# A change to a kernel

A Trainium2 kernel in raw Bass. Each change is traced through the code before it is run; then its result is given, and at the end why.

## The inputs

From the reference program:

~~~python
kernel_name = 'mk_xattn_ffn_d1_seqx_r2_a8d380'
~~~

The reference program's inputs, by name, type and shape:

~~~text
x: float32 [2, 1024, 2048]
ctx_4096: float32 [2, 2048, 2048]
L0_xattn_x1_scale: float32 [1]
L0_xattn_x1_zp: float32 [1]
L0_xattn_x2_scale: float32 [1]
L0_xattn_x2_zp: float32 [1]
L0_ffn_gate: float32 [8, 16]
L0_ffn_kernel: float32 [2048, 2048]
L0_ffn_bias: float32 [2048]
L0_ffn_lora_A: float32 [16, 32, 2048]
L0_ffn_lora_B: float32 [16, 2048, 32]
L0_ffn_lora_A_shared: float32 [32, 2048]
L0_ffn_lora_B_shared: float32 [2048, 32]
~~~

## The kernel

This version passes the check below. Parts that the changes do not touch are left out, as marked.

~~~python
from contextlib import ExitStack
import concourse.bass as bass
from concourse import mybir
F32 = mybir.dt.float32
F16 = mybir.dt.float16
BF16 = mybir.dt.bfloat16
I32 = mybir.dt.int32
I16 = mybir.dt.int16
ALU = mybir.AluOpType
ACT = mybir.ActivationFunctionType
AX = mybir.AxisListType
RED = bass.bass_isa.ReduceOp
# ... lines 13 to 20 stand in the diff
P_SCALE = 2.0 ** -9
W_TOP = 2.0 ** 13
TINY = 2.0 ** -40
EXPONENT = 0x7F800000
def build(nc, x, ctx_in, par, w, bias, lora_a, lora_b, lora_as, lora_bs, out):
    NBATCH, TOK, D = x.shape
    KT = D // P
    TILES = TOK // P
    NW = 512
    NBLK = D // NW
    NG = 4
    GU = KT // NG
    NGATE = par.shape[1] - 4
    RANK = lora_bs.shape[0]
    NQ = lora_a.shape[2]
    GPB = NGATE // NBATCH
    GT = TOK // GPB
    TPG = GT // P
    RQ = RANK // NQ
    GQ = RQ * NGATE
    R2 = 2 * RANK
    ag_scratch = nc.dram_tensor("ag_scratch", (P, NGATE, KT, RANK), F32, kind="Internal").ap()
    a_scratch = nc.dram_tensor("a_scratch", (NGATE, P, KT, 2 * R2), F16, kind="Internal").ap()
# ... lines 44 to 48 left out
    out_v = out.rearrange("b (t p) (j n) -> b p t j n", p=P, n=NW)
    w_v = w
    ctx_v = ctx_in
    with ExitStack() as es:
        def sb(name, shape, dt):
            return es.enter_context(nc.sbuf_tensor(name, shape, dt))
        def sem(name):
            return es.enter_context(nc.semaphore(name))
        x2 = sb("x2", [P, TILES, D], F32)
        lhs = sb("lhs", [P, 2, KT, TOK], F16)
        ring = sb("ring", [P, NG, 2, GU, NW], F16)
        stage = sb("stage", [P, 2, GU, NW], F32)
        xn = sb("xn", [P, D], F32)
        hl = sb("hl", [P, 2, D], F16)
        ap_st = sb("ap_st", [P, D], F32)
        b_st = sb("b_st", [P, GPB, NW], F16)
        bias_sb = sb("bias_sb", [P, NW], F32)
        ones = sb("ones", [P, P], F16)
        pats_sb = sb("pats_sb", [P, 4 + NGATE + RQ + 3 * GQ], F32)
        stats = sb("stats", [P, 2, NBLK, 6], F32)
        sc = sb("sc", [P, 116], F32)
        psum = es.enter_context(nc.psum_tensor("psum", [P, 8, NW], F32))
        lhs_q = lhs[:, 0, :, :].bitcast(BF16)
        ring_q = ring[:, :, :, :, :].bitcast(BF16)
        hl_q = hl[:, :, :].bitcast(BF16)
        ring_i = ring[:, :, :, :, :].bitcast(I16)
        ring32 = ring[:, :, :, :, :].bitcast(F32)
        a_st = ap_st[:, 0:D // 2].bitcast(F16).rearrange("p (k m) -> p k m", k=KT)
        p_st = ap_st[:, D // 2:D].bitcast(F16).rearrange("p (g h t) -> p g h t", g=GPB, h=2)
# ... lines 78 to 84 stand in the diff
        KC = KT // NBLK
        def slot(c):
            return low[:, c * D:(c + 1) * D]
        def la_slot(c):
            return slot(c).rearrange("p (q i) -> p q i", q=NQ)
        lb_slot = la_slot
        halves = [v[:, h * D // 2:(h + 1) * D // 2] for v in (hl32, xn[:, :], ap_st[:, :]) for h in range(2)]
        PT = TILES // 2
        q_slots = [v.bitcast(BF16) for v in halves] + [ring_q[:, g, 1, :, :].rearrange("p u n -> p (u n)") for g in range(2)]
        q_ints = [v.bitcast(I16) for v in halves] + [ring_i[:, g, 1, :, :].rearrange("p u n -> p (u n)") for g in range(2)]
        spare_q = b_st[:, :, :].rearrange("p g n -> p (g n)").bitcast(BF16)
# ... lines 96 to 99 left out
        a_gates = slot(2).rearrange("p (g k r) -> p g k r", g=GPB, k=KT)
        a_f16 = slot(3).bitcast(F16).rearrange("p (n k m) -> p n k m", n=2, k=KT)
        bst32 = b_st[:, :, :].rearrange("p g n -> p (g n)").bitcast(F32)
        bsh = bst32[:, KT * RANK:2 * KT * RANK]
        ones_b = bias_sb[:, P:P + P // 2].bitcast(BF16)
        ident_b = bias_sb[:, P + P // 2:2 * P].bitcast(BF16)
        def turn_bank(h):
            return psum[:, PT + 2 * h:PT + 2 * h + 2, :].rearrange("p b (k i) -> p (b k) i", i=P)
        def turn_cols(t, h):
            return lhs_q[:, h * KT // 2:(h + 1) * KT // 2, t * P:(t + 1) * P]
        def ash(b):
            return (slot(0) if b else bst32)[:, 0:KT * RANK].rearrange("p (k r) -> p k r", k=KT)
        def w_first(g):
            return slot(g % 2)
        ident = bias_sb[:, 0:P]
# ... lines 115 to 121 left out
        (SP0, SP1, SP2, SP3, IS1, IS2, S12, SPARE, D2S, KD, T0, T1, MX_A, MX_W, MX_B, PW_A, PW_W, PW_B,
         SA, ISA, SS, RSTD, ROUND_BACK, VEPS, ROOT, D1, ONE) = [col(i) for i in range(27)]
# ... lines 124 to 129 left out
        def of_block(first, j):
            return sc[:, first + j:first + j + 1] if isinstance(j, int) else sc[:, bass.ds(j + first, 1)]
# ... lines 132 to 137 left out
        def pair_cols(first, p):
            return sc[:, first + 2 * (p % 2):first + 2 * (p % 2) + 2]
        def tile_col(first, t):
            return sc[:, first + t % 4:first + t % 4 + 1]
# ... lines 142 to 147 left out
        psum_full = sem("psum_full")
# ... lines 149 to 182 left out
        pats = sem("pats")
# ... lines 184 to 199 left out
        a_in = sem("a_in")
        red_in = sem("red_in")
        red_out = sem("red_out")
        a_dram = [sem("a_dram0"), sem("a_dram1")]
        peaks = sem("peaks")
        be_full = sem("be_full")
        bg_dram = [sem(f"bg_dram{n}") for n in range(NBLK)]
        scales = sem("scales")
        grouped = sem("grouped")
        folded = sem("folded")
        summed = sem("summed")
# ... lines 211 to 217 stand in the diff
        p_hi = sem("p_hi")
        p_ready = sem("p_ready")
        bias_in = sem("bias_in")
        biased = sem("biased")
        stored = sem("stored")
        MAXED = 2
        def x_uses(b):
            return NBLK * NG - (0 if b else 2)
        def first_use(b, maxed):
            return b * (x_uses(0) + NBLK * (NG + 2) + maxed * (NBLK - 1))
        def place1(b, j, g, maxed):
# ... lines 229 to 250 left out
        def blk(b, ph, j):
            return j + (b * 2 + ph) * NBLK
# ... lines 253 to 256 left out
        def ring_uses(b, ph, j):
            return blk(b, ph, j) * (NG - 1)
        def x_freed(b, j, g):
            return (ring_free, ring_uses(b, 0, j) + g + 1) if g < NG - 1 else (psum_full, (blk(b, 0, j) + 1) * TILES)
        CB = TILES - 1
# ... lines 262 to 273 left out
        def _(sp):
            for c in range(NBLK):
                sp.dma_start(x2[:, 0, c * NW:(c + 1) * NW], x_tile[0, 0][:, c * NW:(c + 1) * NW]).then_inc(x0_in[c], 16)
# ... lines 277 to 279 left out
            def turn_y(b, t):
# ... lines 281 to 283 left out
                if t == 0:
                    for n in range(2):
                        sp.wait_ge(a_dram[n], 16 * (b + 1) * (GPB // 2))
                sp.dma_start_transpose(lhs[:, 1, :, t * P:(t + 1) * P], hl[:, 1, :]).then_inc(turned[1], 16)
            def load_ctx(b, j, gs):
                for g in gs:
# ... lines 290 to 294 left out
                    elif b:
# ... lines 296 to 300 left out
            def load_gates(b):
# ... lines 302 to 308 left out
                sp.dma_start(a_gates, ag_scratch[:, b * GPB:(b + 1) * GPB, :, :]).then_inc(ag_in, 16)
# ... lines 310 to 317 left out
            for t in range(PT, TILES):
# ... lines 319 to 366 left out
            def w_block(b, j, gs=range(NG)):
                for g in gs:
# ... lines 369 to 372 left out
            def load_b(b, j, h):
                i = half_b(b, j, h)
                sp.wait_ge(converted, grp_b(b, j, h) - 1)
                g0 = b * GPB + 2 * h
                cols = bass.ds(j * NW, NW)
                for half in range(2):
# ... lines 379 to 381 left out
                    sp.dma_start(stage[p0 + RANK:p0 + R2, i % 2, 0:2, :],
                                 lora_bs[:, cols].unsqueeze(1).to_broadcast([RANK, 2, NW])).then_inc(stage_in[i % 2], 16)
            def load_a(b, g):
                n = b * GPB + g
# ... lines 386 to 388 left out
            for b in range(NBATCH):
# ... lines 390 to 404 left out
                for n in range(2):
                    sp.wait_ge(a_dram[n], 16 * (b + 1) * (GPB // 2))
# ... lines 407 to 434 left out
        def _(pool):
            def load_x(tiles):
                for t in tiles:
                    pool.dma_start(x2[:, t, :], x_tile[0, t]).then_inc(x_in[t], 16)
# ... lines 439 to 447 left out
            pool.memset(ident, 0.0).then_inc(pats, 1)
            pool.wait_ge(pats, 1)
            pool.affine_select(out=ident, in_=ident, compare_op=ALU.not_equal, fill=1.0, base=0,
                               pattern=[[-1, P]], channel_multiplier=1).then_inc(pats, 1)
            pool.memset(g_pad, 0.0).then_inc(pats, 1)
            pool.memset(NEG_HALF, -0.5).then_inc(pats, 1)
            pool.memset(ones_b[:, :], ONES).then_inc(pats, 1)
            pool.memset(ones[:, :], ONES).then_inc(pats, 1)
            pool.wait_ge(pats, 4)
# ... lines 457 to 474 left out
                pool.dma_start(ag_scratch[:, :, c * KC:(c + 1) * KC, :],
                               a_part[c].rearrange("p (g k r) -> p g k r", g=NGATE, k=KC)).then_inc(ag_dram[c], 16)
            def load_next_x(b, t):
                pool.wait_ge(q_rows, t + SUMS * b)
                pool.sem_inc(go, 1)
                pool.dma_start(xn[:, :], x_tile[b][bass.ds(t, 1), :, :].rearrange("a p d -> p (a d)")).then_inc(x_in[0], 16)
            def largest(n, src, dst):
                pool.wait_ge(red_in, n)
                pool.partition_all_reduce(dst, src, P, RED.max).then_inc(red_out, 1)
            def load_residual(b, j):
# ... lines 485 to 492 stand in the diff
                if reg:
                    pool.wait_ge(biased, bb * TILES)
                    pool.sem_inc(go, 1)
                else:
                    pool.wait_ge(psum_full, (blk(b, 0, NBLK - 1) + 1) * TILES)
                pool.dma_start(bias_sb[:, :], bias_row[:, bass.ds(j * NW, NW)].to_broadcast([P, NW])).then_inc(bias_in, 16)
                pool.wait_ge(bias_in, (bb + 1) * 16)
                for t in range(TILES):
                    if not reg:
                        pool.wait_ge(normed2, b * TILES + t + 1)
                    v = x2[:, t, bass.ds(j * NW, NW)]
                    pool.tensor_tensor(v, v, bias_sb[:, :], ALU.add).then_inc(biased, 1)
            def store(b, j, bk, tiles=range(TILES)):
                for t in tiles:
                    pool.wait_ge(evicted, bk * TILES + t + 1)
                    pool.sem_inc(go, 1)
                    pool.dma_start(out_v[b][:, t, bass.ds(j, 1), :].rearrange("p a n -> p (a n)"),
                                   x2[:, t, bass.ds(j * NW, NW)]).then_inc(stored, 16)
# ... lines 511 to 516 stand in the diff
                        pool.wait_ge(be_act, c + 1)
                        pool.wait_ge(be_dve, c + 1)
                        pool.dma_start(bg_rows[:, :, c * NW:(c + 1) * NW],
# ... lines 520 to 530 stand in the diff
                store(b, 0, blk(b, 1, 0))
                if b + 1 < NBATCH:
                    pool.wait_ge(y_lo, TILES * (b + 1))
                with pool.Fori(1, NBLK - 1) as j:
                    if b + 1 < NBATCH:
                        load_next_x(b + 1, LNB * (j - 1))
                    add_bias(b, j, j + blk2(b, 0), True)
                    if b + 1 < NBATCH:
                        for i in range(1, LNB):
                            load_next_x(b + 1, LNB * (j - 1) + i)
                    if b == 0:
                        pool.wait_ge(red_in, j + 4)
                        pool.sem_inc(go, 1)
                        pool.partition_all_reduce(PW_W, MX_W, P, RED.max).then_inc(red_out, 1)
                    store(b, j, j + blk(b, 1, 0))
# ... lines 546 to 554 left out
                for t in range(TILES):
                    pool.wait_ge(evicted, blk(b, 1, NBLK - 1) * TILES + t + 1)
                    pool.dma_start(out_v[b][:, t, NBLK - 1, :], x2[:, t, (NBLK - 1) * NW:D]).then_inc(stored, 16)
            pool.wait_ge(stored, 16 * NBATCH * NBLK * TILES)
        @block.scalar
        def _(act):
# ... lines 561 to 563 left out
            def relu_rows(t):
                act.wait_ge(normed, t + 1 if t < 2 else t // 2 + 2)
                act.activation(q_ints[t], x2[:, t, :], ACT.Relu, bias=tile_col(SHIFT1, t),
                               scale=tile_col(SCALE1, t)).then_inc(relued, 1)
            def turn_out(t, hs):
                for h in hs:
                    act.wait_ge(turn_full, 2 * t + h + 1)
                    act.activation(turn_cols(t, h), turn_bank(h), ACT.Copy).then_inc(turn_high if h else turn_low, 1)
# ... lines 572 to 577 left out
            def quantise_next(b, t, h, read):
# ... lines 579 to 581 left out
                act.activation(xn[:, :], xn[:, :], ACT.Relu, bias=Z1, scale=IS1).then_inc(relued, 1)
# ... lines 583 to 590 left out
            def split_hi(b, t):
                act.wait_ge(normed2, b * TILES + t + 1)
                if t == 0 and b == 0:
                    act.wait_ge(turn_full, 2 * PT)
# ... lines 595 to 598 left out
                act.activation(hl[:, 0, :], xn[:, :], ACT.Copy).then_inc(y_hi, 1)
            def conv_ctx(b, j, g, n_in):
# ... lines 601 to 606 left out
                elif b == 0 and j == 1:
                    act.wait_ge(q_turned[6 + g], 16)
                    act.wait_ge(dve_rows, 2 + g)
                act.activation(ring_i[:, g, j % 2, :, :], stage[:, i % 2, :, :], ACT.Relu, bias=Z2, scale=IS2).then_inc(act_conv, 1)
            def conv_head(g):
                act.wait_ge(head_in[g - 2], 16)
                act.activation(ring_i[:, g, 0, :, :].rearrange("p (h u) n -> p h (u n)", h=2), head_buf(g), ACT.Relu,
                               bias=Z2, scale=IS2).then_inc(head_act, 1)
            def conv_w(j, g, i, n_in, freed):
# ... lines 616 to 619 left out
                act.activation(ring[:, g, 0, :, :], stage[:, i % 2, :, :], ACT.Copy, scale=of_block(CW0, j)).then_inc(act_conv, 1)
            def conv_b(j, h, i, n_in, freed):
# ... lines 622 to 625 left out
                act.activation(b_st[:, 2 * h:2 * h + 2, :], stage[:, i % 2, 0:2, :], ACT.Copy, scale=of_block(CB0, j)).then_inc(act_conv, 1)
# ... lines 627 to 649 left out
            def ctx_block(b, j, gs=range(NG)):
                for g in gs:
                    conv_ctx(b, j, g, in_ctx(b, j, g))
            def w_groups(b, j, gs):
                for g in gs:
# ... lines 655 to 659 left out
            def b_groups(b, j):
                for h in range(2):
                    conv_b(j, h, half_b(b, j, h), in_b(b, j, h),
                           (psum_full, blk(b, 1, j) * TILES))
            def product_p(b, g):
                n = b * GPB + g
                bank = ax_bank[g]
                act.wait_ge(p_sum, n + 1)
                act.activation(p_st[:, g, 0, :], psum[:, bank, GT:2 * GT], ACT.Copy,
                               scale=P_SCALE).then_inc(p_hi, 1)
            def a_eff_out(k):
# ... lines 671 to 678 left out
                act.activation(a_part[c].rearrange("p (g k r) -> p g k r", g=NGATE, k=KC)[:, :, k % KC, :].rearrange(
                                   "p g (q r) -> p q r g", q=NQ),
                               psum[:, k % TILES, 0:NQ * GQ].rearrange("p (q r g) -> p q r g", q=NQ, g=NGATE),
                               ACT.Copy).then_inc(pa_act, 1)
            def shared_hi(b):
# ... lines 684 to 690 left out
                for n in range(2):
                    last = act.activation(a_f16[:, n, :, RANK:R2], ash(b), ACT.Copy, scale=SA)
                last.then_inc(a_hi, 1)
            def gate_hi(b, g):
                if g >= 2:
                    act.wait_ge(a_dram[g % 2], 16 * (b * (GPB // 2) + g // 2))
                act.activation(a_f16[:, g % 2, :, 0:RANK], a_gates[:, g, :, :], ACT.Copy, scale=SA).then_inc(a_hi, 1)
            def b_eff_out(c):
# ... lines 699 to 701 left out
                act.activation(b_part[c][:, 0:NW], psum[:, 2 * c, :], ACT.Copy).then_inc(be_act, 1)
# ... lines 703 to 711 left out
            relu_rows(2)
            relu_rows(3)
            turn_out(2, [0])
            conv_head(2)
            turn_out(3, [0])
            conv_head(3)
            for t in range(PT, TILES):
                relu_rows(t)
            for b in range(NBATCH):
                def column(j):
                    n = b * NBLK + j
# ... lines 723 to 729 stand in the diff
                def row_terms(first, last):
                    for t in range(TILES):
                        row_term(t, first, last)
                if b == 0:
                    act.wait_ge(gmat_in, 1)
                    column(0)
                    for t in range(SUMS):
                        sum_rows(t)
                    act.wait_ge(rows_ready, b + 1)
                    for t in range(TILES):
                        row_term(t, 0, 1)
# ... lines 741 to 809 left out
                if b + 1 < NBATCH:
                    for t in range(LNL, TILES):
                        quantise_next(b + 1, t, t % 2, turns1(b + 1, t % 2) - 32)
                    ctx_block(b + 1, 0)
        @block.tensor
        def _(pe):
            def bank_free(k, t):
                if not (isinstance(k, int) and k == 0):
                    pe.wait_ge(evicted, (k - 1) * TILES + t + 1)
            def group1(j, t, g):
# ... lines 820 to 827 stand in the diff
                    pe.wait_ge(head_conv, g - 1)
                else:
                    pe.wait_ge(converted, grp1(b, j, g) + 1)
            def column_sum(b, j):
                n = b * NBLK + j
                if n:
                    pe.wait_ge(summed, n)
# ... lines 835 to 840 stand in the diff
                    for g in range(NG):
                        for u in range(GU):
# ... lines 843 to 853 stand in the diff
                        pe.wait_ge(turned[t % 2], turns1(b, t))
                    else:
                        if t < PT:
                            pe.wait_ge(turn_low, t + 1)
                            pe.wait_ge(turn_high, t + 1)
# ... lines 859 to 864 stand in the diff
                pe.wait_ge(gmat_in, 1)
                pe.wait_ge(la_in[c], 16)
                for kk in range(KC):
                    bank = (c * KC + kk) % TILES
                    if c < 2:
                        pe.wait_ge(evicted, bank + 1)
                    else:
                        pe.wait_ge(pa_act, (c - 2) * KC + kk + 1)
                    for q in range(NQ):
                        last = pe.matmul(psum[:, bank, q * GQ:(q + 1) * GQ], la_slot(c)[:, q, kk * P:(kk + 1) * P], gmat,
                                         start=True, stop=True)
                    last.then_inc(pa_full, 1)
            def b_effective(n):
# ... lines 878 to 881 left out
                for h in range(2):
                    last = pe.matmul(psum[:, n, :], g_pad[:, (1 - h) * GQ:(3 - h) * GQ], lb_slot(c)[:, 2 * (n % 2) + h, :],
                                     start=(h == 0), stop=(h == 1))
                last.then_inc(be_full, 1)
            def turn(t):
# ... lines 887 to 889 left out
                for h in range(2):
                    if t:
                        pe.wait_ge(turn_high if h else turn_low, t)
                    for k in range(KT // 2):
                        kk = h * KT // 2 + k
                        last = pe.matmul(turn_bank(h)[:, k, :], q_slots[t][:, kk * P:(kk + 1) * P], ident_b,
                                         start=True, stop=True)
                    last.then_inc(turn_full, 1)
            def first_block():
# ... lines 899 to 904 left out
                            tile_start(0, 0, t)
                        group1(0, t, g)
                turn(2)
                turn(3)
                for t in range(2, PT):
                    tile_start(0, 0, t)
                    for g in range(2):
                        group1(0, t, g)
                for g in range(2, NG):
                    ring_ready(0, 0, g)
# ... lines 915 to 926 stand in the diff
                    b_effective(n)
            def first_by_tile(b, j):
                tail = 2 if j == NBLK - 1 else 0
                for t in range(TILES - tail):
                    tile_start(b, j, t)
                    for g in range(NG):
                        if t == 0:
                            ring_ready(b, j, g)
# ... lines 935 to 950 stand in the diff
                    if t == 0:
                        pe.wait_ge(converted, gi + g + 1)
                    base_group(t, g)
            def last_bases(k):
                for t in (TILES - 2, TILES - 1):
                    bank_free(k, t)
                for g in range(NG):
                    for t in (TILES - 2, TILES - 1):
                        base_group(t, g)
            def high_group(t, g):
                for u in range(GU):
                    kk = g * GU + u
                    hi = lhs[:, 0, kk, t * P:(t + 1) * P]
                    pe.matmul(psum[:, t, :], hi, ring[:, g, 0, u, :], start=(kk == 0), stop=False)
                    pe.matmul(psum[:, t, :], hi, ring[:, g, 1, u, :], start=False, stop=False)
            def low_group(t, g):
                for u in range(GU):
                    lo = lhs[:, 1, g * GU + u, t * P:(t + 1) * P]
                    pe.matmul(psum[:, t, :], lo, ring[:, g, 0, u, :], start=False, stop=False)
            def base_group(t, g):
                for u in range(GU):
# ... lines 972 to 974 left out
                    pe.matmul(psum[:, t, :], hi, ring[:, g, 0, u, :], start=(kk == 0), stop=False)
                    pe.matmul(psum[:, t, :], hi, ring[:, g, 1, u, :], start=False, stop=False)
                    last = pe.matmul(psum[:, t, :], lo, ring[:, g, 0, u, :], start=False, stop=False)
                if g == NG - 1:
                    last.then_inc(base_done, 1)
                elif t == TILES - 1:
                    last.then_inc(ring_free, 1)
            def delta(t):
                g, c = t // TPG, t % TPG * P
                pe.matmul(psum[:, t, :], p_st[:, g, 0, c:c + P], b_st[:, g, :], start=False, stop=False)
                pe.matmul(psum[:, t, :], p_st[:, g, 1, c:c + P], b_st[:, g, :], start=False,
                          stop=True).then_inc(psum_full, 1)
            def lora_in(b, g):
                bank = ax_bank[g]
                pe.wait_ge(a_in, 16 * (b * GPB + g + 1))
                k = blk(b, 1, 0)
                pe.wait_ge(evicted, (k - 1) * TILES + bank + 1 if g < 2 else k * TILES + bank + 1)
                for kk in range(KT):
                    for h in range(2):
                        last = pe.matmul(psum[:, bank, 0:GT], a_st[:, kk, :], lhs[:, h, kk, g * GT:(g + 1) * GT],
                                         start=(kk == 0 and h == 0), stop=(kk == KT - 1 and h == 1))
                last.then_inc(ax_done, 1)
            for b in range(NBATCH):
# ... lines 998 to 1001 left out
                k = blk(b, 1, 0)
# ... lines 1003 to 1029 left out
                def delta0(t):
                    if t == 0:
                        pe.wait_ge(converted, grp_b(b, 0, 1) + 1)
                    if t % TPG == 0:
                        pe.wait_ge(p_ready, b * GPB + t // TPG + 1)
# ... lines 1035 to 1053 left out
                with pe.Fori(1, NBLK) as j:
                    for t in range(TILES - 2):
                        base(b, t, j, j + blk(b, 1, 0), grp_w(b, j, 0))
# ... lines 1057 to 1062 left out
                    last_bases(j + blk(b, 1, 0))
# ... lines 1064 to 1066 left out
        def _(dve):
            steps = [0]
            def then(ins, lap=None):
                steps[0] += 1
                ins.then_inc(chain, 1)
                dve.wait_ge(chain, steps[0] if lap is None else lap + steps[0])
            dve.wait_ge(par_in, 16)
            then(dve.memset(ROUND_BACK, -(ROUND + CENTRE)))
            then(dve.memset(ONE, 1.0))
            then(dve.reciprocal(IS1, S1))
            then(dve.reciprocal(IS2, S2))
# ... lines 1078 to 1084 stand in the diff
            def lora_pattern():
                dve.wait_ge(pats, 3)
                then(dve.tensor_reduce(eye, ident.rearrange("p (n r) -> p r n", r=RQ), AX.X, ALU.add))
                dve.tensor_tensor(gmat.rearrange("p (r g) -> p r g", g=NGATE),
                                  eye.unsqueeze(2).to_broadcast([P, RQ, NGATE]),
                                  gate_p.unsqueeze(1).to_broadcast([P, RQ, NGATE]), ALU.mult).then_inc(gmat_in, 1)
            def statistics(tiles, lap=None, first=0):
                for c, part in list(enumerate(tiles))[first:]:
                    last = dve.bn_stats(stats[:, 0, c, :], part)
                then(last, lap)
                if lap is not None:
                    dve.sem_inc(go_dve, 1)
                then(dve.bn_aggr(MV, stats[:, 0, :, :]), lap)
                dve.tensor_scalar(VEPS, MV[:, 1:2], EPS, None, ALU.add).then_inc(var_ready, 1)
            def inverse_root(m, factor, lap=None):
                dve.wait_ge(rooted, m + 1)
                then(dve.reciprocal(RSTD, ROOT), lap)
                then(dve.tensor_scalar(T0, RSTD, RSTD, VEPS, ALU.mult, ALU.mult), lap)
                then(dve.tensor_scalar(T0, T0, -0.5, 1.5, ALU.mult, ALU.add), lap)
                then(dve.tensor_scalar(RSTD, RSTD, T0, factor, ALU.mult, ALU.mult), lap)
            def norm_next(b, t, lap=None):
                dve.wait_ge(x_in[0], t * 16 + 16)
                statistics([xn[:, c * NW:(c + 1) * NW] for c in range(NBLK)], lap)
                inverse_root(t + norm_no(b, 0, 0), 1.0, lap)
                dve.tensor_scalar(xn[:, :], xn[:, :], MV[:, 0:1], RSTD, ALU.subtract, ALU.mult).then_inc(normed, 1)
                dve.wait_ge(relued, t + TILES * b + 1)
                dve.tensor_scalar(xn[:, :], xn[:, :], 255.0, ROUND, ALU.min, ALU.add).then_inc(rounded, 1)
            def stats1(t, parts=range(NBLK)):
                if t:
                    dve.wait_ge(x_in[t], 16)
                for c in parts:
                    if t == 0:
                        dve.wait_ge(x0_in[c], 16)
                    last = dve.bn_stats(stats[:, t % 2, c, :], x2[:, t, c * NW:(c + 1) * NW])
                if NBLK - 1 in parts:
                    then(last)
            def variance(tiles):
                i0, i1 = tiles[0] % 2, tiles[-1] % 2 + 1
                for i in range(i0, i1):
                    then(dve.bn_aggr(MV2[:, i, :], stats[:, i, :, :]))
                dve.tensor_scalar(VEPS2[:, i0:i1], MV2[:, i0:i1, 1], EPS, None, ALU.add).then_inc(pair_var, 1)
            def scale_rows(tiles, n):
                i0, i1 = tiles[0] % 2, tiles[-1] % 2 + 1
                p = tiles[0] // 2
# ... lines 1129 to 1131 left out
                then(dve.tensor_tensor(t2, root, root, ALU.mult))
                then(dve.tensor_tensor(t2, t2, veps, ALU.mult))
                then(dve.tensor_scalar(t2, t2, -0.5, 1.5, ALU.mult, ALU.add))
                scale, shift = pair_cols(SCALE1, p)[:, i0:i1], pair_cols(SHIFT1, p)[:, i0:i1]
                then(dve.scalar_tensor_tensor(out=scale, in0=root, scalar=IS1, in1=t2, op0=ALU.mult, op1=ALU.mult))
                then(dve.tensor_tensor(t2, MV2[:, i0:i1, 0], scale, ALU.mult))
                dve.tensor_scalar(shift, t2, -1.0, Z1, ALU.mult, ALU.add).then_inc(normed, 1)
                dve.wait_ge(normed, n + 1)
            def round1(t):
                dve.wait_ge(relued, t + 1)
                dve.tensor_scalar(q_slots[t], q_ints[t], 255.0, -CENTRE, ALU.min, ALU.add).then_inc(rounded, 1)
            def turn_out(t):
                dve.wait_ge(turn_full, 2 * t + 2)
                dve.tensor_copy(turn_cols(t, 1), turn_bank(1)).then_inc(turn_high, 1)
            def sum_rows(t):
                dve.wait_ge(rounded, t + 1)
                dve.tensor_reduce(RSUM[:, t:t + 1], q_slots[t], AX.X, ALU.add).then_inc(dve_rows, 1)
            def row_terms(b):
# ... lines 1150 to 1161 stand in the diff
                                  ALU.min, ALU.add).then_inc(converted, 1)
                if b or j:
                    add_group(b, j, g)
            def head_group(g):
                dve.wait_ge(head_act, g - 1)
                dve.tensor_scalar(ring_q[:, g, 0, :, :], ring_i[:, g, 0, :, :], 255.0, -CENTRE,
                                  ALU.min, ALU.add).then_inc(head_conv, 1)
            def add_group(b, j, g):
                n = b * NBLK + j
                m = n - 1
                if g:
                    dve.wait_ge(converted, grp1(b, j, g) + 1)
                    if n == 1 and g == 1:
                        dve.wait_ge(turn_full, 2 * PT)
                    if g > 1:
                        dve.wait_ge(grouped, m * (NG - 1) + g - 1)
                    dve.tensor_tensor(qsum4, ring_q[:, 0, j % 2, :, :] if g == 1 else qsum4, ring_q[:, g, j % 2, :, :],
                                      ALU.add).then_inc(grouped, 1)
                if g == NG - 1:
                    dve.wait_ge(grouped, (m + 1) * (NG - 1))
                    dve.tensor_tensor(qsum[:, 0:2 * NW], qsum[:, 0:2 * NW], qsum[:, 2 * NW:4 * NW],
                                      ALU.add).then_inc(folded, 1)
                    dve.wait_ge(folded, m + 1)
                    dve.tensor_tensor(qfold[:, n % 2, :], qsum[:, 0:NW], qsum[:, NW:2 * NW], ALU.add).then_inc(summed, 1)
            def w_group(b, j, g):
                dve.wait_ge(act_conv, act_w(b, j, g) + 1)
                if isinstance(j, int) and j == 0:
                    dve.wait_ge(*x_freed(b, NBLK - 1, g))
                dve.scalar_tensor_tensor(out=ring[:, g, 1, :, :], in0=stage[:, half_w(b, g), :, :], scalar=of_block(CW0, j),
                                         in1=ring[:, g, 0, :, :], op0=ALU.mult, op1=ALU.subtract).then_inc(converted, 1)
            def b_pair(b, j, h):
                dve.wait_ge(act_conv, act_b(b, j, h) + 1)
                v = b_st[R2:P, 2 * h:2 * h + 2, :]
                dve.scalar_tensor_tensor(out=v, in0=stage[R2:P, half_b(b, j, h), 0:2, :], scalar=of_block(CB0, j)[R2:P, :],
# ... lines 1196 to 1202 stand in the diff
            def early_stats2(b, t):
                dve.wait_ge(evicted, blk(b, 0, NBLK - 2) * TILES + t + 1)
                for c in range(NBLK - 1):
                    dve.bn_stats(stats[:, t % 2, c, :], x2[:, t, c * NW:(c + 1) * NW])
            def late_stats2(b, t, first=NBLK - 1):
                dve.wait_ge(evicted, blk(b, 0, NBLK - 1) * TILES + t + 1)
                for c in range(first, NBLK):
                    last = dve.bn_stats(stats[:, t % 2, c, :], x2[:, t, c * NW:(c + 1) * NW])
                then(last)
                then(dve.bn_aggr(MV, stats[:, t % 2, :, :]))
                dve.tensor_scalar(VEPS, MV[:, 1:2], EPS, None, ALU.add).then_inc(var_ready, 1)
            def stats2(b, t):
                late_stats2(b, t, 0)
            def norm2(b, t):
                inverse_root(norm_no(b, 1, t), Y_SCALE)
                dve.tensor_scalar(xn[:, :], x2[:, t, :], MV[:, 0:1], RSTD, ALU.subtract, ALU.mult).then_inc(normed2, 1)
            def low2(b, t):
                n = b * TILES + t
                dve.wait_ge(y_hi, n + 1)
                if n == 0:
                    dve.wait_ge(bg_dram[3], 16)
                    dve.wait_ge(turn_full, 2 * PT)
                else:
                    dve.wait_ge(turned[1], turns2(b, t - 1, 1) if t else turns1(b, TILES - 1))
                dve.tensor_tensor(hl[:, 1, :], xn[:, :], hl[:, 0, :], ALU.subtract).then_inc(y_lo, 1)
            def evict2(b, j, t):
                cols = bass.ds(j * NW, NW)
                dve.wait_ge(psum_full, (blk(b, 1, 0) + j) * TILES + t + 1)
                dve.wait_ge(biased, (blk2(b, 0) + j) * TILES + t + 1)
                v = x2[:, t, cols]
                dve.scalar_tensor_tensor(out=v, in0=psum[:, t, :], scalar=of_block(INVS0, j), in1=v,
                                         op0=ALU.mult, op1=ALU.add).then_inc(evicted, 1)
            def product_p(b, g):
                n = b * GPB + g
                bank = ax_bank[g]
                dve.wait_ge(ax_done, n + 1)
                then(dve.tensor_copy(p_part[:, g, :], psum[R2:P, bank, 0:GT]))
                for h in range(2):
                    last = dve.tensor_tensor(psum[h * R2:(h + 1) * R2, bank, GT:2 * GT], psum[0:R2, bank, 0:GT],
                                             p_part[:, g, :], ALU.add)
                last.then_inc(p_sum, 1)
                dve.wait_ge(p_sum, n + 1)
                dve.wait_ge(p_hi, n + 1)
                dve.scalar_tensor_tensor(out=p_st[:, g, 1, :], in0=psum[:, bank, GT:2 * GT],
                                         scalar=P_SCALE, in1=p_st[:, g, 0, :],
                                         op0=ALU.mult, op1=ALU.subtract).then_inc(p_ready, 1)
            def power_of_two(dst, src):
                then(dve.tensor_scalar(T0, src, TINY, None, ALU.max))
                then(dve.tensor_scalar(dst.bitcast(I32), T0.bitcast(I32), EXPONENT, None, ALU.bitwise_and))
            def evict_and_convert(b, j):
                if b == 0 and j == 0:
                    row_terms(b)
                    for t in range(TILES):
                        evict1(b, j, t)
                    ctx_group(b, j + 1, 0)
                    ctx_group(b, j + 1, 1)
                    peak_a(0)
                    peak_a(1)
                    ctx_group(b, j + 1, 2)
                    peak_a(2)
                    ctx_group(b, j + 1, 3)
                    return
# ... lines 1265 to 1271 stand in the diff
                if b == 0 and j == 2:
                    max_of_first_w(1)
                for t in range(4):
                    evict1(b, j, t)
                if j == 1:
                    shared_low(b)
                    gate_low(b, 0)
                    gate_low(b, 1)
                ctx_group(b, j + 1, 2)
                for t in range(4, 6):
# ... lines 1282 to 1291 left out
            def peaks_a():
# ... lines 1293 to 1295 left out
                then(dve.tensor_reduce(T0, AMX, AX.X, ALU.max))
                dve.tensor_tensor(MX_A, MX_A, T0, ALU.max).then_inc(red_in, 1)
            def peak_b(c):
                dve.wait_ge(be_full, 2 * c + 2)
                dve.wait_ge(ag_dram[c], 16)
                dve.tensor_copy(b_part[c][:, NW:2 * NW], psum[:, 2 * c + 1, :]).then_inc(be_dve, 1)
# ... lines 1302 to 1312 left out
            def power_a():
# ... lines 1314 to 1316 left out
                then(dve.tensor_scalar(SA, SA, A_TOP, None, ALU.mult))
                dve.reciprocal(ISA, SA).then_inc(a_scale, 1)
            def shared_low(b):
                dve.wait_ge(a_hi, b * (GPB + 1) + 1)
                for n in range(2):
                    last = dve.scalar_tensor_tensor(out=a_f16[:, n, :, R2 + RANK:2 * R2], in0=ash(b), scalar=SA,
                                                    in1=a_f16[:, n, :, RANK:R2], op0=ALU.mult, op1=ALU.subtract)
                last.then_inc(a_lo, 1)
            def gate_low(b, g):
                dve.wait_ge(a_hi, b * (GPB + 1) + g + 2)
                dve.scalar_tensor_tensor(out=a_f16[:, g % 2, :, R2:R2 + RANK], in0=a_gates[:, g, :, :],
                                         scalar=SA, in1=a_f16[:, g % 2, :, 0:RANK],
                                         op0=ALU.mult, op1=ALU.subtract).then_inc(a_lo, 1)
            def power_b():
# ... lines 1331 to 1334 left out
                then(dve.tensor_scalar(PW_B, PW_B, SA, W_TOP, ALU.mult, ALU.mult))
# ... lines 1336 to 1349 left out
            def all_of_w(j):
# ... lines 1351 to 1357 left out
                dve.tensor_reduce(MX_W, WMX, AX.X, ALU.max).then_inc(red_in, 1)
            SCALE_STEPS = 7
            def product_scale(j, lap=None):
# ... lines 1361 to 1363 left out
                then(dve.tensor_scalar(T0, PW_W, TINY, None, ALU.max), lap)
                then(dve.tensor_scalar(PW_W.bitcast(I32), T0.bitcast(I32), EXPONENT, None, ALU.bitwise_and), lap)
                then(dve.reciprocal(PW_W, PW_W), lap)
                then(dve.tensor_scalar(PW_W, PW_W, Y_SCALE * W_TOP, None, ALU.mult), lap)
                then(dve.tensor_tensor(SS, PW_B, PW_W, ALU.min), lap)
                then(dve.tensor_scalar(of_block(CW0, j), SS, 1.0 / Y_SCALE, None, ALU.mult), lap)
                then(dve.tensor_tensor(of_block(CB0, j), SS, ISA, ALU.mult), lap)
# ... lines 1371 to 1374 left out
            dve.wait_ge(pats, 2)
# ... lines 1376 to 1398 left out
            head_group(2)
            turn_out(3)
            scale_rows([4, 5], 3)
            head_group(3)
            stats1(6, range(2))
            round1(4)
            stats1(6, range(2, NBLK))
            round1(5)
            stats1(7)
            variance([6, 7])
# ... lines 1409 to 1415 stand in the diff
            for b in range(NBATCH):
                for j in range(NBLK - 1):
                    evict_and_convert(b, j)
                    if b == 0 and j == 0:
                        peak_a(3)
                        peaks_a()
                        peaks_b()
                    if b == 0 and j == 1:
                        max_of_first_w(0)
# ... lines 1425 to 1431 stand in the diff
                    power_b()
                early_stats2(b, 0)
                evict1(b, j, 0)
                late_stats2(b, 0)
                if b == 0:
                    product_scale(0)
                early_stats2(b, 1)
                norm2(b, 0)
                evict1(b, j, 1)
                late_stats2(b, 1)
# ... lines 1442 to 1554 left out
~~~

## The check

Each version is built for the chip and then run in the instruction-level simulator with its race detector on. The run must end, and the outputs must be finite and agree with the reference within bounds. A version can fail by a data race, a semaphore race, a deadlock, NaN or inf, wrong values, a read of memory that it has not written, or a refusal by the build. The simulator fills memory that was never written with NaN and refuses most reads of bytes that still belong to an earlier tile. The race detector takes semaphore waits and drains, with what follows from them, as order. Queue order serves between TensorE's matmuls and transposes, except in the row-tile case below; on another engine it does not order a compute instruction's write after an earlier compute instruction's read, whatever the distance. It also counts as data races, when nothing orders them, two engines on one PSUM bank and 32-partition quadrant, reads included; two matmuls from different row tiles of one tiling mode into one bank and quadrant; and two Pool instructions in which different Q7 cores both read or both write the same 16 partitions, the cores being counted from each operand's start partition. A wait on an engine's compute instruction covers its earlier compute instructions. Most reads of SBUF or PSUM bytes last written under another tensor's name are refused, padding included.

## Change 1, to the kernel above

~~~diff
--- before.py
+++ after.py
@@ -13,8 +13,7 @@
 P = 128
 ROUND = 1.5 * 2.0 ** 23
 CENTRE = 127.0
-ONES = 2.0 ** 5
-COL_SCALE = 2.0 ** -16
+ONES = 1.0
 EPS = 1e-5
 Y_SCALE = 2.0 ** 9
 A_TOP = 2.0 ** 3
@@ -78,7 +77,6 @@
         p_part = ap_st[0:R2, D // 2:D].rearrange("p (g t) -> p g t", g=GPB)
         qsum = xn[:, 0:D // 2].bitcast(F16)
         qsum4 = qsum.rearrange("p (u n) -> p u n", u=GU)
-        col_parts = bias_sb[:, :].bitcast(F16).rearrange("p (h n) -> p h n", h=2)
         qfold = xn[:, D // 2 + NW:D].bitcast(F16).rearrange("p (h n) -> p h n", h=2)
         low = lhs[:, 1, :, :].rearrange("p k t -> p (k t)").bitcast(F32)
         hl32 = hl[:, :, :].rearrange("p h d -> p (h d)").bitcast(F32)
@@ -211,7 +209,7 @@
         csum_full = sem("csum_full")
         rows_ready = sem("rows_ready")
         with_row = sem("with_row")
-        col_hi = sem("col_hi")
+        with_col = sem("with_col")
         col_ready = sem("col_ready")
         ax_done = sem("ax_done")
         p_sum = sem("p_sum")
@@ -485,8 +483,14 @@
                 pool.wait_ge(stored, 16 * (blk2(b, 0) - (0 if j == NBLK - 1 else 1)) * TILES)
                 pool.dma_start(x2[:, :, j * NW:(j + 1) * NW],
                                x_tok[b][:, :, j * NW:(j + 1) * NW]).then_inc(res_in[j], 16)
-            def store_a(b):
-                for g in range(GPB):
+            def add_column(b, j, tiles=range(TILES)):
+                pool.wait_ge(col_ready, b * NBLK + j + 1)
+                for t in tiles:
+                    pool.wait_ge(with_row, (2 + j) * TILES + t + 1 if b else min(j, 1) * TILES + t + 1)
+                    v = x2[:, t, j * NW:(j + 1) * NW]
+                    pool.tensor_tensor(v, v, bias_sb[:, :], ALU.add).then_inc(with_col, 1)
+            def store_a(b, gs):
+                for g in gs:
                     pool.wait_ge(a_lo, b * (GPB + 1) + g + 2)
                     pool.dma_start(a_scratch[b * GPB + g], a_f16[:, g % 2, :, :]).then_inc(a_dram[g % 2], 16)
             def add_bias(b, j, bb, reg):
@@ -511,6 +515,7 @@
             bias_row = bias.rearrange("(a n) -> a n", a=1)
             for b in range(NBATCH):
                 if b == 0:
+                    add_column(b, 0)
                     for c in range(NBLK):
                         store_a_part(c)
                     for c in range(NBLK):
@@ -520,11 +525,17 @@
                                        b_part[c].rearrange("p (q o) -> p q o", q=NQ // 2)).then_inc(bg_dram[c], 16)
                     largest(1, MX_A, PW_A)
                     largest(2, MX_B, PW_B)
-                    store_a(b)
-                    largest(3, MX_W, PW_W)
                 else:
                     load_residual(b, NBLK - 1)
-                    store_a(b)
+                    add_column(b, 0)
+                add_column(b, 1)
+                store_a(b, [0, 1])
+                add_column(b, 2)
+                store_a(b, [2, 3])
+                add_column(b, 3, [0])
+                if b == 0:
+                    largest(3, MX_W, PW_W)
+                add_column(b, 3, range(1, TILES))
                 add_bias(b, 0, blk2(b, 0), False)
                 if b == 0:
                     largest(4, MX_W, PW_W)
@@ -723,7 +734,9 @@
                     act.wait_ge(csum_full, n + 1)
                     if b and j < 2:
                         act.wait_ge(biased, b * NBLK * TILES)
-                    act.activation(col_parts[:, n % 2, :], psum[:, CB, :], ACT.Copy, scale=D1).then_inc(col_hi, 1)
+                    if n:
+                        act.wait_ge(with_col, n * TILES)
+                    act.activation(bias_sb[:, :], psum[:, CB, :], ACT.Copy, scale=D1).then_inc(col_ready, 1)
                 def row_term(t, first, last):
                     v = x2[:, t, first * NW:last * NW]
                     act.activation(v, v, ACT.Identity, bias=RC[:, t:t + 1]).then_inc(with_row, 1)
@@ -820,8 +833,10 @@
                 for u in range(GU):
                     k = g * GU + u
                     last = pe.matmul(psum[:, t, :], lhs_q[:, k, t * P:(t + 1) * P], ring_q[:, g, j % 2, u, :],
-                                     start=(k == 0), stop=False)
-                if g < NG - 1 and t == TILES - 1:
+                                     start=(k == 0), stop=(k == KT - 1))
+                if g == NG - 1:
+                    last.then_inc(psum_full, 1)
+                elif t == TILES - 1:
                     last.then_inc(ring_free, 1)
             def ring_ready(b, j, g):
                 if b == 0 and j == 0 and g >= 2:
@@ -835,6 +850,8 @@
                     bank_free(blk(b, 0, j), CB)
                     if n == 1:
                         pe.wait_ge(be_dve, NBLK)
+                    if n == 1:
+                        pe.wait_ge(pats, 6)
                     pe.matmul(psum[:, CB, :], ones[:, :], qfold[:, n % 2, :], start=True, stop=True).then_inc(csum_full, 1)
                 else:
                     pe.wait_ge(pats, 5)
@@ -843,11 +860,6 @@
                             last = pe.matmul(psum[:, CB, :], ones_b[:, :], ring_q[:, g, 0, u, :],
                                              start=(g == 0 and u == 0), stop=(g == NG - 1 and u == GU - 1))
                     last.then_inc(csum_full, 1)
-            def column_term(b, j, tiles):
-                n = b * NBLK + j
-                pe.wait_ge(col_ready, n + 1)
-                for t in tiles:
-                    pe.matmul(psum[:, t, :], ones[:, :], col_parts[:, n % 2, :], start=False, stop=True).then_inc(psum_full, 1)
             def tile_start(b, j, t):
                 if j == 0:
                     if b:
@@ -859,6 +871,8 @@
                         else:
                             pe.wait_ge(q_turned[t], 16)
                 bank_free(blk(b, 0, j), t)
+                if t == CB:
+                    pe.wait_ge(col_ready, b * NBLK + j + 1)
                 if b == 0 and j == 1:
                     pe.wait_ge(be_dve if t % 2 else be_act, t // 2 + 1)
             def a_effective(c):
@@ -915,12 +929,10 @@
                     for t in range(PT):
                         group1(0, t, g)
                 column_sum(0, 0)
-                pe.wait_ge(pats, 6)
                 for t in range(PT, TILES):
                     tile_start(0, 0, t)
                     for g in range(NG):
                         group1(0, t, g)
-                    column_term(0, 0, range(t + 1) if t == PT else [t])
                 for c in range(NBLK):
                     a_effective(c)
                 for n in range(8):
@@ -935,16 +947,12 @@
                         group1(j, t, g)
                     if t == (0 if j else 2):
                         column_sum(b, j)
-                    first = 1 if tail else TILES // 2 - 1
-                    if t >= first:
-                        column_term(b, j, range(t + 1) if t == first else [t])
                 if tail:
                     for t in range(TILES - tail, TILES):
                         tile_start(b, j, t)
                     for g in range(NG):
                         for t in range(TILES - tail, TILES):
                             group1(j, t, g)
-                    column_term(b, j, range(TILES - tail, TILES))
             def base(b, t, j, k, gi):
                 bank_free(k, t)
                 for g in range(NG):
@@ -1078,7 +1086,7 @@
             then(dve.tensor_tensor(S12, S1, S2, ALU.mult))
             then(dve.tensor_scalar(T0, Z1, -1.0, CENTRE, ALU.mult, ALU.add))
             then(dve.tensor_scalar(T1, Z2, -1.0, CENTRE, ALU.mult, ALU.add))
-            then(dve.tensor_scalar(D1, T0, COL_SCALE, None, ALU.mult))
+            then(dve.tensor_tensor(D1, T0, S12, ALU.mult))
             then(dve.tensor_tensor(D2S, T1, S12, ALU.mult))
             dve.tensor_scalar(KD, T0, D2S, float(D), ALU.mult, ALU.mult).then_inc(consts, 1)
             dve.wait_ge(consts, 1)
@@ -1150,12 +1158,6 @@
                 dve.wait_ge(q_rows, SUMS + b * TILES)
                 dve.wait_ge(dve_rows, TILES - SUMS)
                 dve.tensor_scalar(RC, RSUM, D2S, KD, ALU.mult, ALU.add).then_inc(rows_ready, 1)
-            def column_low(b, j):
-                n = b * NBLK + j
-                v = col_parts[P // 2:P, n % 2, :]
-                dve.wait_ge(col_hi, n + 1)
-                dve.scalar_tensor_tensor(out=v, in0=psum[P // 2:P, CB, :], scalar=D1[P // 2:P, :], in1=v,
-                                         op0=ALU.mult, op1=ALU.subtract).then_inc(col_ready, 1)
             def ctx_group(b, j, g):
                 dve.wait_ge(act_conv, act1(b, j, g) + 1)
                 dve.tensor_scalar(ring_q[:, g, j % 2, :, :], ring_i[:, g, j % 2, :, :], 255.0, -CENTRE,
@@ -1196,7 +1198,7 @@
                                          in1=v, op0=ALU.mult, op1=ALU.subtract).then_inc(converted, 1)
             def evict1(b, j, t):
                 dve.wait_ge(psum_full, blk(b, 0, j) * TILES + t + 1)
-                dve.wait_ge(with_row, (2 + j) * TILES + t + 1 if b else min(j, 1) * TILES + t + 1)
+                dve.wait_ge(with_col, (b * NBLK + j) * TILES + t + 1)
                 v = x2[:, t, j * NW:(j + 1) * NW]
                 dve.scalar_tensor_tensor(out=v, in0=psum[:, t, :], scalar=S12, in1=v,
                                          op0=ALU.mult, op1=ALU.add).then_inc(evicted, 1)
@@ -1265,7 +1267,6 @@
                 if j == 0:
                     row_terms(b)
                 ctx_group(b, j + 1, 0)
-                column_low(b, j)
                 ctx_group(b, j + 1, 1)
                 if b == 0 and j == 1:
                     power_a()
@@ -1409,7 +1410,6 @@
             scale_rows([6, 7], 4)
             round1(6)
             round1(7)
-            column_low(0, 0)
             for t in range(SUMS, TILES):
                 sum_rows(t)
             LAP = 6 * LNB + SCALE_STEPS
@@ -1425,7 +1425,6 @@
                     if b == 0 and j == 2:
                         max_of_first_w(2)
                 j = NBLK - 1
-                column_low(b, j)
                 if b == 0:
                     max_of_first_w(3)
                     all_of_w(0)
~~~

### Trace

**Step 1, the diff in order.**
- Constants: `ONES` goes from 2^5 to 1.0 and `COL_SCALE` goes.
- The `col_parts` view (two F16 halves of `bias_sb`) goes.
- Semaphore `col_hi` becomes `with_col`.
- Pool gains `add_column`: it reads `bias_sb` and reads and writes `x2`. `store_a` takes a list of gates.
- The Pool schedule interleaves `add_column(b, 0..3)` with `store_a` and `largest`.
- ACT `column` writes all of `bias_sb` in F32 from bank CB = 7, waits on `with_col`, and increments `col_ready`.
- PE `group1` closes the group and increments `psum_full`. `column_term` goes. `column_sum` takes the `pats` 6 wait. `tile_start` waits on `col_ready` at t == CB.
- DVE: `D1 = T0 * S12`, `column_low` goes, and `evict1` waits on `with_col` instead of `with_row`.

**Step 2, arithmetic.** Is the column term still scaled properly? `evict1` forms psum * S12 + v. The term now enters v as colsum * D1 with D1 = T0 * S12. Previously it entered psum unscaled by S12. ones = 1.0 makes colsum the plain sum over partitions, equal on every output row, so `bias_sb` holds the same row on all partitions. The values agree.

**Step 3, psum_full counts.** `group1` with g == 3 increments once per tile. In block 0 tiles 0 to 3 finish in t order, then 4 to 7, giving 8. In a tail block tiles 0 to 5 go first; then the g loop ends with t = 6, 7, giving 8. Each block still adds 8 in t order. `stop` now falls on k == KT-1, the last matmul of the group. `ring_free` remains for g < 3 at t = 7.

**Step 4, bank 7.** `column_sum` writes psum[:, 7, :] and ACT reads it. Can tile 7 overwrite it early? `tile_start` with t == CB waits `col_ready` n+1, and ACT's activation makes that increment. For n = 1, `column_sum` has `bank_free` (evicted 8) and `be_dve` 4. That sum comes after t = 0's group, before tile 7. Closed. The `ones` operand is first read by `column_sum` n = 1, where the moved `pe.wait_ge(pats, 6)` stands.

**Step 5, ACT's write of bias_sb.** At n = 0 it overwrites `ident`, `ones_b` and `ident_b`. The PE reads of `ident_b` in `turn(0..3)` precede `column_sum(0, 0)` on PE, and `ones_b` is read by that sum itself, so `csum_full` 1 covers both. DVE's reads of `ident` are behind `gmat_in`, which ACT awaits. For n = 1 ACT waits `with_col` 8, which is every Pool read of block 0. For b = 1, j = 0 it waits `biased` and `with_col` 32. Closed against the printed readers; the remaining names on lines 115 to 121 are left out.

**Step 6, x2.** Pool's add on tile t waits `with_row`: at b = 0, j = 0 that is t+1; at j = 1, t+9; at j = 3, t+9. At b = 1, j = 0 it is 16+t+1. These are the counts `evict1` used. `evict1` now waits `with_col` (b*4+j)*8+t+1, an increment following that add, so the ACT, Pool, DVE chain holds.

**Step 7, deadlock.** Could Pool hold back an add that DVE needs? `evict1(0, 1, t)` needs `add_column(0, 1)`, placed behind `largest(2, MX_B, PW_B)`. `peaks_b` is called before j = 1's evictions, so red_in can reach it. `store_a(b, [0, 1])` needs `gate_low` 0 and 1, called after four evictions of j = 1, whose adds precede it on Pool. `store_a(b, [2, 3])` needs `gate_low` 2 and 3, whose calls are in left-out lines; nothing printed shows a cycle. `largest(3)` needs `all_of_w(0)`, which DVE calls before `evict1(b, 3, 0)`. No cycle is shown.

**Step 8, the next writer of bias_sb.** After `add_column(b, 3, range(1, TILES))` Pool calls `add_bias(b, 0, blk2(b, 0), False)`. With reg False its only wait is
`pool.wait_ge(psum_full, (blk(b, 0, NBLK - 1) + 1) * TILES)`
and then `pool.dma_start(bias_sb[:, :], ...)`. Does that order the DMA's write after Pool's own reads of `bias_sb` by `pool.tensor_tensor(v, v, bias_sb[:, :], ALU.add)`?

For b = 0 the wait is `psum_full` 32. Tile 7 of block 3 needs `bank_free`: `evicted` (3-1)*8+8 = 24, which implies `with_col` 24. It also needs `col_ready` 4, where ACT waited `with_col` 24. The ring inputs come from `ctx_group(b, 3, ...)`, converted during j = 2. None of these implies `with_col` 25 to 32. PE can therefore reach 32 before the adds of block 3 finish, and no later wait stands between the add of t = 7 and the DMA.

**Step 9, might queue order close it?** The last add, t = 7, is issued right before, with completion increment `with_col` 32, and nothing on Pool waits for that count. The DMA engines move the bytes themselves, and the Trainium skill's GPSIMD page says that consecutive Pool instructions are no barrier between the Q7 cores: cores start the next one while others still work on the last. The check also gives no order by the queue to a write after an earlier compute instruction's read on a non-TensorE engine. The reg path has `pool.wait_ge(biased, bb * TILES)` for just this hazard. Before the change the readers of `bias_sb` in this phase were PE matmuls that `psum_full` covered. `column_term`'s removal took that cover away, since the reads are now Pool's and `psum_full` no longer follows them.

**Step 10, other Pool accesses.** The following `add_bias` add on x2 waits `normed2`, which follows the block 3 evictions and hence `with_col`, but that wait comes after the DMA is issued. The wait on `bias_in` is also after it. Neither helps. At b = 1 the same pair recurs with `psum_full` (blk(1, 0, 3)+1)*8.

**Step 11, weighing.** Values, PSUM bank 7 and the semaphore counts hold on the printed lines. The unordered pair is Pool's read of `bias_sb` in the last `add_column` against the bias DMA's write of the same 512 columns. No printed wait closes it, and it does not depend on a schedule for a detector that tracks order. A deadlock through unseen `gate_low` placement is only a remote possibility. The forecast is a data race on `bias_sb` in batch 0.

Verdict before the run: it fails with a data race (chance of passing: 7 in 100).

### Result

The version failed with a data race.

~~~text
RaceCondition: Single-core race (core 0)
WRITE(bias_sb) without proper synchronization with prior op READ(bias_sb) which is Pool instruction #80, but this WRITE is only synchronized with Pool instructions through #67. The current op is SDMA packets on SWDGE queue 0 (qPoolDynamic) engines 0,1,2,3,4,5,6,7,8,9,10,11,12,13,14,15 (#25 on engine 0).
Prior Instruction I-665 :  PL TensorTensor wait:S[with_row]>=16 out=[dt.float32@x2_set+15872:[[16384, 128], [1, 512]]] in=[dt.float32@x2_set+15872:[[16384, 128], [1, 512]], dt.float32@bias_sb_set:[[512, 128], [1, 512]]] op=AluOpType.add  update:S[with_col]++1
Current Instruction I-667 :  PL DMACopy wait:S[psum_full]>=32 out=[dt.float32@bias_sb_set:[[512, 128], [1, 512]]] in=[dt.float32@in_bias_set:[[0, 128], [1, 512]]] queue=qPoolDynamic mode=Copy oob_is_err=True cce_op=AluOpType.bypass single_packet=False ant_dge_precooked=False  update:S[bias_in]+=16
~~~

## Trying a fix

Step 8 found this fault: read #80, the block 3 add of tile 7 with `with_row` 16, against the `bias_sb` DMA behind only `psum_full` 32. The non-reg branch of `add_bias` must wait for every `with_col` count, 32 and then 64, covering both batches.

~~~diff
--- before.py
+++ after.py
@@ -500,4 +500,5 @@
                 else:
                     pool.wait_ge(psum_full, (blk(b, 0, NBLK - 1) + 1) * TILES)
+                    pool.wait_ge(with_col, (b + 1) * NBLK * TILES)
                 pool.dma_start(bias_sb[:, :], bias_row[:, bass.ds(j * NW, NW)].to_broadcast([P, NW])).then_inc(bias_in, 16)
                 pool.wait_ge(bias_in, (bb + 1) * 16)
~~~

Four blocks of eight adds give 32 per batch, all issued by Pool before this wait, so it orders each read before the DMA and cannot block itself. Later increments come from Pool after the wait, so no semaphore race follows. The remaining risk is a second fault behind the first: left-out readers of `bias_sb`, or a cycle through the left-out calls of `gate_low` that only the rest of the run would show. Chance of passing: 82 in 100.

The patched version passed the check.

The run confirms that the race is gone and that nothing behind it fails the check; the patched version was not run on a chip. The added wait cures the fault in both batches. The `psum_full` wait kept above it guards no printed reader of `bias_sb` any more, since `column_term` is gone.

## Why change 1 failed

The deciding rule is the check's: off TensorE, queue order does not put a write after an earlier compute instruction's read. Before the change the last readers, the `column_term` matmuls, incremented `psum_full` themselves.

On a chip, the Trainium skill's GPSIMD page says that Q7 cores do not hold each other back between Pool instructions. Whether the DMA's first byte, about 1 µs later by the DMA page, could overtake a lagging core is not run.

The trace in hindsight. The forecast was right. Step 8 decided it, by asking which `with_col` value `psum_full` 32 implies; the answer, 24, recounts correctly. Step 9 is false in "the readers of `bias_sb` in this phase were PE matmuls": the removed `column_low` on DVE also read it through `in1=v`. It was covered too, since it incremented `col_ready`, which PE awaited, so the conclusion stands. Steps 5 and 7 rested partly on left-out lines (115 to 121, the calls of `gate_low` 2 and 3). The patched version's pass settles both doubts for the check. The recurrence in batch 1 that step 8's fault has by step 10 is not in the message; the factor `(b + 1)` covers it.

To carry over. When a buffer's readers move from one engine to another, recheck each later overwrite of it: a wait on the old reader's semaphore may no longer cover the new reads, even when the new reader's own queue issues the overwriting DMA.
